# A change to a kernel

A Trainium2 kernel in raw Bass. Each change is traced through the code before it is run; then its result is given, and at the end why.

## The inputs

From the reference program:

~~~python
kernel_name = 'mk_macaron_d1_jaxref_r8_19b785'
_drawn_inputs = setup_inputs
def setup_inputs(seed: int=0):
    np.random.seed(seed)
    _w = jnp.asarray
    def _L0_attn_setup():
        import jax, jax.numpy as jnp
        from jax import lax
        import numpy as np
        D_MODEL, D_INNER, D_STATE, D_CONV, DT_RANK = (128, 256, 16, 4, 64)
        B, L = (2, 128)
        key = jax.random.key(seed)
        ks = jax.random.split(key, 10)
        s = lambda *sh: 1.0 / np.sqrt(sh[0])
        return {'x': jax.random.normal(ks[0], (B, L, D_MODEL), jnp.float32), 'W_in': jax.random.normal(ks[1], (D_MODEL, 2 * D_INNER), jnp.float32) * s(D_MODEL), 'conv_w': jax.random.normal(ks[2], (D_INNER, D_CONV), jnp.float32) * s(D_CONV), 'conv_b': jax.random.normal(ks[3], (D_INNER,), jnp.float32) * 0.1, 'W_x': jax.random.normal(ks[4], (D_INNER, DT_RANK + 2 * D_STATE), jnp.float32) * s(D_INNER), 'W_dt': jax.random.normal(ks[5], (DT_RANK, D_INNER), jnp.float32) * s(DT_RANK), 'b_dt': jax.random.uniform(ks[6], (D_INNER,), jnp.float32, -4.0, -2.0), 'A_log': jnp.log(jnp.broadcast_to(jnp.arange(1, D_STATE + 1, dtype=jnp.float32), (D_INNER, D_STATE))), 'D_param': jnp.ones((D_INNER,), jnp.float32), 'W_out': jax.random.normal(ks[7], (D_INNER, D_MODEL), jnp.float32) * s(D_INNER)}
    _L0_attn_in = _L0_attn_setup()
    def _L0_ffn_setup():
        import jax, jax.numpy as jnp
        import numpy as np
        B, S, H = (2, 128, 128)
        E, F = (8, 512)
        GATE_TEMP = 0.1
        key = jax.random.key(seed)
        ks = jax.random.split(key, 6)
        s_h = 1.0 / np.sqrt(H)
        s_f = 1.0 / np.sqrt(F)
        return {'hidden_states': jax.random.normal(ks[0], (B, S, H), dtype=jnp.float32), 'w_router': jax.random.normal(ks[1], (H, E), dtype=jnp.float32) * s_h, 'w_gating': jax.random.normal(ks[2], (H, E), dtype=jnp.float32) * s_h, 'w_gate': jax.random.normal(ks[3], (E, H, F), dtype=jnp.float32) * s_h, 'w_up': jax.random.normal(ks[4], (E, H, F), dtype=jnp.float32) * s_h, 'w_down': jax.random.normal(ks[5], (E, F, H), dtype=jnp.float32) * s_f}
    _L0_ffn_in = _L0_ffn_setup()
    _d = {'L0_attn_x': _L0_attn_in['x'], 'L0_attn_W_in': _L0_attn_in['W_in'], 'L0_attn_conv_w': _L0_attn_in['conv_w'], 'L0_attn_conv_b': _L0_attn_in['conv_b'], 'L0_attn_W_x': _L0_attn_in['W_x'], 'L0_attn_W_dt': _L0_attn_in['W_dt'], 'L0_attn_b_dt': _L0_attn_in['b_dt'], 'L0_attn_A_log': _L0_attn_in['A_log'], 'L0_attn_D_param': _L0_attn_in['D_param'], 'L0_attn_W_out': _L0_attn_in['W_out'], 'L0_ffn_w_router': _L0_ffn_in['w_router'], 'L0_ffn_w_gating': _L0_ffn_in['w_gating'], 'L0_ffn_w_gate': _L0_ffn_in['w_gate'], 'L0_ffn_w_up': _L0_ffn_in['w_up'], 'L0_ffn_w_down': _L0_ffn_in['w_down']}
    _x0 = _d['L0_attn_x']
    _d['L0_attn_x'] = jax.random.normal(jax.random.fold_in(jax.random.key(seed), 1), (4, 1024, 128), dtype=_x0.dtype)
    del _x0
    return _d
def setup_inputs(seed=0):
    import zlib
    import numpy as np
    out = dict(_drawn_inputs(seed))
    spreads = {'L0_attn_D_param': (1.0, 0.2)}
    factors = {}
    for name, (base, spread) in spreads.items():
        noise = np.random.default_rng([zlib.crc32(name.encode()), seed]).standard_normal(out[name].shape)
        drawn = base * np.exp(spread * noise) if base else spread * noise
        out[name] = jnp.asarray(drawn.astype(out[name].dtype))
    for name, factor in factors.items():
        out[name] = (out[name] * factor).astype(out[name].dtype)
    return out
~~~

## The kernel

This version passes the check below. Parts that the changes do not touch are left out, as marked.

~~~python
from contextlib import ExitStack
import numpy as np
import concourse.bass as bass
from concourse import mybir
ALU = mybir.AluOpType
ACT = mybir.ActivationFunctionType
AX = mybir.AxisListType
F32 = mybir.dt.float32
F32R = mybir.dt.float32r
P = 128
T = 512
NT = 8
SUB = T // P
E = 8
FC = 4
SLOTS = E * FC
NS = 16
RT = 64
LAG = 2
NH = LAG + 2
XR = 5
NA = 3
NG = 3
NB = 4 - NG
CR = 3
HR = 4
BR = 3
EPS_LN = 1e-5
EPS_CW = 1e-9
ORDER = [(0, 0), (0, 1), (0, 2), (0, 3), (1, 0), (0, 4), (1, 1), (0, 5), (1, 2), (0, 6), (1, 3), (0, 7), (1, 4), (1, 5), (1, 6), (1, 7)]
NPOS = len(ORDER)
POSITION = {kt: p for p, kt in enumerate(ORDER)}
PREP = 8
LOADR = 7
LATE = 24
LEAD = 2.8
HELD = 3.4
BURST = 2
def timetable():
    steps = []
    clock = {"pe": 0.0, "v": 0.0, "a": 0.0, "p": 0.0}
    free = [(0.0, b, None) for b in range(NB)]
    def step(*what, after=0.0, **work):
        steps.append(what)
        for e, c in work.items():
            clock[e] = after = max(clock[e], after) + c
        return after
    def give(b, sem, value, at):
        free.append((at, b, (sem, value)))
        free.sort(key=lambda f: f[0])
    def until(at):
        while clock["pe"] < at:
            yield False
    def until_v(at):
        while max(clock["v"], clock["pe"]) < at:
            yield False
    def take():
        while not free or free[0][0] > clock["pe"]:
            yield False
        return free.pop(0)[1:]
    ln = {"lock": False}
    xn = {"by": None, "lock": False}
    rm = {"by": (), "lock": False}
    x1, x2, ready, scanned = {}, {}, {}, {}
    acc_done, prepared = set(), set()
    norms = [0]
    def norm(b, what, rows=False):
        while ln["lock"]:
            yield False
        ln["lock"] = True
        q = norms[0]
        norms[0] += 1
        at = step("ln_stats", q, b, what, v=2.2, p=1.1)
        yield from until_v(at + .3)
        while xn["lock"]:
            yield False
        xn["lock"] = True
        at = step("ln_x", q, b, xn["by"], after=at, v=.2, a=2.0)
        ln["lock"] = False
        yield from until(at + 0.7)
        while rows and rm["lock"]:
            yield False
        if rows:
            rm["lock"] = True
        bk = yield from take()
        at = step("ln_t", q, bk, pe=.6)
        xn["by"] = ("m_tr", q + 1)
        xn["lock"] = False
        return q, bk[0], at
    def prep(p):
        kind, t = ORDER[p]
        q, b, at = yield from norm(t % XR, ("x", t) if kind == 0 else ("x2", t))
        at = step("p_xf", p, q, b, after=at, a=.6)
        give(b, "a_xf", p + 1, at)
        yield True
        step("p_xh", p, after=at, a=.62, p=1.3)
        yield from until(at)
        bk = yield from take()
        at = step("p_logits", p, bk, pe=1.5)
        yield "logits"
        yield from until_v(at)
        at = step("p_max", p, bk[0], after=at, v=.5)
        give(bk[0], "v_sub", p + 1, at)
        yield True
        at = step("p_exp", p, after=at, a=3.0)
        yield from until_v(at)
        at = step("p_norm", p, after=at, v=.6)
        yield True
        step("p_sum", p, v=.6)
        yield True
        step("p_cw", p, v=.4)
        yield True
        step("p_ct", p, v=.2)
        weights["laid"] = p + 1
        weight_loads()
    weights = {"laid": 0, "next": 0, "used": 0}
    def weight_loads():
        while weights["next"] < min(weights["laid"] * E, weights["used"] + CR):
            step("cw_load", weights["next"])
            weights["next"] += 1
    def weigh(g):
        at = step("acc", g, after=clock["pe"], v=.7, p=1.4)
        weights["used"] = g + 1
        weight_loads()
        return at
    def tail(p):
        kind, t = ORDER[p]
        at = weigh(p * E + E - 1)
        acc_done.add(p)
        yield from until(at + 1.0)
        bk = yield from take()
        at = step("acc_t", p, bk, pe=.6)
        yield from until_v(at)
        at = step("acc_add", p, bk[0], after=at, v=.7)
        give(bk[0], "v_x1", p + 1, at)
        if kind == 0:
            x1[t] = at
    def before(t):
        while rm["lock"]:
            yield False
        q, b, at = yield from norm(t % XR, ("x1", t), rows=True)
        at = step("b_xn", t, q, b, rm["by"], after=at, a=.6, v=.8)
        give(b, "v_rm", t + 1, at)
        yield from until(at)
        for j in range(4):
            bk = yield from take()
            at = step("b_in", t, j, bk, pe=.7, a=1.2 if j < 2 else .6)
            give(bk[0], "a_win", 4 * t + j + 1, at)
            if j < 2:
                win_at = at
            yield True
        yield from until_v(win_at)
        step("b_halo", t, v=.2)
        for q in range(3):
            for j in range(2):
                at = step("b_conv", t, q, j, v=.75)
                yield True
        for j in range(2):
            at = step("b_silu", t, j, after=at, a=1.3, p=1.3)
            yield True
        yield from until(at)
        bk = yield from take()
        at = step("b_x", t, bk, pe=1.4, a=1.2, v=.7)
        give(bk[0], "v_bc", t + 1, at)
        step("bc_store", t)
        stored.add(t)
        yield from until(at)
        for j in range(2):
            bk = yield from take()
            at = step("b_dt", t, j, bk, pe=.47, a=1.4)
            give(bk[0], "a_relu", 2 * t + j + 1, at)
            yield True
        rm["by"] = (("m_wt", 2 * t + 2),)
        rm["lock"] = False
        at = step("b_soft", t, after=at, a=4.8)
        yield True
        at = step("b_dx", t, after=at, p=4.2)
        yield from until(at)
        at = step("b_y", t, after=at, a=1.3)
        ready[t] = at
        yield True
    decayed, loaded = [0], [0]
    stored = set()
    decay_at = {}
    y_at = [0.0, 0.0]
    def decay(m):
        at = step("s_da", m, a=2.6 + 1.45 * BURST)
        for k in range(BURST):
            decay_at[m + k] = at
        decayed[0] = m + BURST
    def bc_loads(upto):
        while loaded[0] < upto and loaded[0] // NS in stored:
            step("bc_load", loaded[0])
            loaded[0] += 1
    def scans(t):
        def enter(n):
            step("s_b", t, n, v=1.21)
        if decayed[0] == t * NS:
            decay(t * NS)
        bc_loads(t * NS + BR)
        for n in range(2):
            enter(n)
            yield True
        for n in range(NS):
            m = t * NS + n
            for j in range(2):
                at = step("s_scan", t, n, j, after=decay_at[m], v=1.3)
                yield True
            if decayed[0] < NT * NS and decayed[0] + BURST <= m + 1 + NA and (n + 1 + BURST <= NS or t + 1 in ready):
                decay(decayed[0])
            at = step("s_hc", t, n, v=1.3)
            bc_loads(m + 1 + BR)
            for j in range(2):
                clock["p"] = max(clock["p"], at, y_at[j]) + .9
                y_at[j] = clock["p"] + 5.5
            yield True
            if n + 2 < NS:
                enter(n + 2)
                yield True
        scanned[t] = y_at[1]
    def closing(t):
        yield from until_v(scanned[t])
        at = step("s_yz", t, v=1.25)
        yield True
        while rm["lock"]:
            yield False
        at = step("s_split", t, rm["by"], after=at, a=1.3, p=2.6)
        rm["lock"] = True
        yield from until(at + 1.5)
        bk = yield from take()
        at = step("s_out", t, bk, pe=4.5)
        rm["by"] = (("m_wo", t + 1),)
        rm["lock"] = False
        yield from until_v(at)
        at = step("s_add", t, bk[0], after=at, v=.7)
        give(bk[0], "v_x2", t + 1, at)
        x2[t] = at
    def run(gen):
        for _ in gen:
            clock["pe"] += .2
    streams = {}
    begun = {"before": 0, "scans": 0, "closing": 0}
    def advance(k):
        if k not in streams:
            return None
        w = next(streams[k], "end")
        if w == "end":
            del streams[k]
        return w
    def mamba_streams():
        t = begun["closing"]
        if "closing" not in streams and t < NT and t in scanned:
            streams["closing"] = closing(t)
            begun["closing"] += 1
        t = begun["scans"]
        if "scans" not in streams and t < NT and t in ready and ready[t] < clock["pe"]:
            streams["scans"] = scans(t)
            begun["scans"] += 1
        t = begun["before"]
        if "before" not in streams and t < NT and t in x1 and t <= begun["scans"]:
            streams["before"] = before(t)
            begun["before"] += 1
    turn = [0]
    def side(but=None):
        mamba_streams()
        for k in ("tail", "prep", "closing"):
            while k != but and advance(k) is True:
                pass
        turn[0] += 1
        if "scans" in streams and turn[0] % 3 == 0:
            advance("before")
        fill(clock["pe"] + LEAD + 1.0)
    def fill(at):
        while clock["v"] + 1.0 < at:
            mamba_streams()
            if advance("scans") is not True and advance("before") is not True:
                break
    def finish(k):
        while k in streams:
            advance(k)
            if k in streams:
                side(k)
                clock["pe"] += .3
    opening = prep(0)
    while next(opening) != "logits":
        clock["pe"] += .2
    step("w_split", 0, a=1.3, v=1.4)
    sil_at = {}
    for i in range(2):
        at = step("first_g", i, pe=.7)
        sil_at[i] = step("silu", i, after=at, a=.6)
    run(opening)
    total = NPOS * SLOTS
    nd = 0
    for i in range(total):
        p, r = divmod(i, SLOTS)
        clock["pe"] = max(clock["pe"], clock["v"] - HELD)
        if i + 1 < total and i:
            at = step("first_g", i + 1, pe=.7)
            step("silu", i + 1, after=at, a=.6)
            sil_at[i + 1] = clock["a"]
            side()
        fill(sil_at[i])
        step("first", i, pe=.7)
        clock["v"] = max(clock["v"], clock["pe"], sil_at[i]) + .7
        side()
        if i >= LAG:
            step("down", i - LAG, pe=.86)
            nd += 1
            if nd % SLOTS == 0:
# ... lines 311 to 341 left out
    def __init__(self, engine):
        self.engine, self.passed = engine, {}
    def wait_ge(self, sem, value):
        if self.passed.get(id(sem), 0) < value:
            self.passed[id(sem)] = value
            self.engine.wait_ge(sem, value)
def macaron_program(nc, x, W_in, conv_w, conv_b, W_x, W_dt, b_dt, A_log, D_param, W_out,
# ... lines 349 to 352 left out
    with ExitStack() as ctx:
        def sb(name, shape, dt=F32):
            return ctx.enter_context(nc.sbuf_tensor(name, shape, dt))
        WG = sb("WG", [P, 2, E, T], F32R)
        WU = sb("WU", [P, 2, E, T], F32R)
        WD = sb("WD", [P, E, FC, P])
        WI = sb("WI", [P, 2, T], F32R)
        WX = sb("WX", [P, 2, 2, 96], F32R)
        WT = sb("WT", [P, 2, 256], F32R)
        WO = sb("WO", [P, 2, 2, P], F32R)
        WR = sb("WR", [P, 16])
        CON = sb("CON", [P, P])
# ... lines 365 to 369 left out
        XT = sb("XT", [P, XR, SUB, P])
        XN = sb("XN", [P, SUB, P])
        XF = sb("XF", [P, T])
        XH = sb("XH", [P, 2, 2, T], F32R)
        CWB = sb("CWB", [P, CR, T])
        YE = sb("YE", [P, 2, T])
        ACC = sb("ACC", [P, T])
        HB = sb("HB", [P, NH, T])
# ... lines 378 to 384 left out
        mx = sb("mx", [P, SUB, 2])
        zz = sb("zz", [P, SUB, 2])
        pq = sb("pq", [P, SUB, E])
        sm = sb("sm", [P, SUB])
        cwt = sb("cwt", [P, SUB * E])
        BCD = nc.dram_tensor("BCD", [2, 2, NS, T], F32).ap()
        CWD = nc.dram_tensor("CWD", [2, E, T], F32).ap()
        RM = sb("RM", [P, 4, T], F32R)
        DTI = RM[:, 3, :]
        BC = sb("BC", [P, T])
        BCB = sb("BCB", [P, BR, 2, T])
        XS = sb("XS", [P, 2, 2, T + 4])
        HT = sb("HT", [P, 2, 3])
        SZ = sb("SZ", [P, 2, 2, T])
        Y = sb("Y", [P, 2, 2, T])
        DX = sb("DX", [P, 2, 2, T])
        DA = sb("DA", [P, NA, 2, T])
        HS = sb("HS", [P, HR, 2, T])
        car = sb("car", [P, 2, NS])
        PS = ctx.enter_context(nc.psum_tensor("PS", [P, 8, T], F32))
        ident = CON[:, 0:P]
        S = {}
        for n in ("c_small c_con c_acc c_y0 c_y1 c_bcd c_cwd o_x init w_hi w_lo dv "
                  "m_g m_u m_dn m_tr m_lg m_tz m_win m_wx m_wt m_wo "
                  "a_sil a_xn a_xf a_xh a_exp a_neg a_rmh a_win a_tap a_yc a_ych a_dbl a_abs a_relu a_sexp a_soft a_yd a_da a_yh "
                  "v_h v_ve v_nm v_sub v_norm v_cw v_ye v_x1 v_mset v_rm v_halo v_cv v_bc v_db v_sc v_hc v_yz v_x2 "
                  "p_acc p_rs p_xl p_ycl p_dt p_dx p_yl").split():
            S[n] = ctx.enter_context(nc.semaphore(n))
        for b in range(CR):
            S[f"c_cwb{b}"] = ctx.enter_context(nc.semaphore(f"c_cwb{b}"))
        for b in range(BR):
            S[f"c_bc{b}"] = ctx.enter_context(nc.semaphore(f"c_bc{b}"))
        for t in range(NT):
            S[f"c_x{t}"] = ctx.enter_context(nc.semaphore(f"c_x{t}"))
        for e in range(E):
            for k in "gud":
                S[f"c_w{k}{e}"] = ctx.enter_context(nc.semaphore(f"c_w{k}{e}"))
        NCON, NSMALL = 3, 13
        def f32(ap):
            return ap.bitcast(F32)
        def bank(b):
            return PS[:, NG + 4 + b, :]
        stI = DA[:, 0, 0, :]
# ... lines 428 to 430 left out
        def stage(e, k):
            return (HS[:, 0, k, :], HS[:, 1, k, :], HS[:, 2, k, :], DX[:, 1, k, :])[e % 4]
        def gate(i):
            return PS[:, i % NG, :]
        def up(i):
            return PS[:, NG + i % 2, :]
        def expert(g):
            return PS[:, NG + 2 + g % 2, :]
        def wait_summed(eng, n):
            p, e = divmod(n, E - 1)
            if e == E - 2:
                eng.wait_ge(S["p_acc"], p + 1)
            else:
                eng.wait_ge(S["c_acc"], 16 * (p * (E - 2) + e + 1))
        def wait_count(eng, at):
            if at is not None:
                eng.wait_ge(S[at[0]], at[1])
        def wait_x(eng, what):
            kind, t = what
            if kind == "x":
                eng.wait_ge(S[f"c_x{t}"], 16)
            elif kind == "x1":
                eng.wait_ge(S["v_x1"], POSITION[0, t] + 1)
            else:
                eng.wait_ge(S["v_x2"], t + 1)
# ... lines 456 to 459 left out
            def w_load(e):
                if e >= 4:
                    wt.wait_ge(S["w_lo"], 2 * (e - 4) + 1)
                sy.dma_start(stage(e, 0), w_gate[e]).then_inc(S[f"c_wg{e}"], 16)
                if e >= 4:
                    wt.wait_ge(S["w_lo"], 2 * (e - 4) + 2)
                sy.dma_start(stage(e, 1), w_up[e]).then_inc(S[f"c_wu{e}"], 16)
                sy.dma_start(WD[:, e, :, :], w_down[e].rearrange("(c p) n -> p c n", p=P)).then_inc(S[f"c_wd{e}"], 16)
# ... lines 468 to 530 left out
        def _(pe):
            wt = Waits(pe)
            def three(o, w, m, sem, first=True, last=True):
                pe.matmul(o, w[0], m[0], start=first, stop=False)
                pe.matmul(o, w[0], m[1], start=False, stop=False)
                z = pe.matmul(o, w[1], m[0], start=False, stop=last)
                if sem:
                    z.then_inc(S[sem], 1)
            for s in steps:
# ... lines 540 to 548 left out
                elif k == "p_logits":
# ... lines 550 to 552 left out
                    for j in range(SUB):
                        z = pe.matmul(bank(b)[:, j * 16:j * 16 + 16], XF[:, j * P:(j + 1) * P], WR[:, :],
                                      start=True, stop=True)
                    z.then_inc(S["m_lg"], 1)
                elif k == "first_g":
                    i = s[1]
                    p, r = divmod(i, SLOTS)
                    e, c = divmod(r, FC)
                    wt.wait_ge(S["w_lo"], 2 * e + 1)
                    wt.wait_ge(S["a_xh"], p + 1)
                    wt.wait_ge(S["p_xl"], p + 1)
                    if i >= NG:
                        wt.wait_ge(S["a_sil"], i - NG + 1)
                    cols = slice(c * P, (c + 1) * P)
                    three(gate(i), (WG[:, 0, e, cols], WG[:, 1, e, cols]), (XH[:, p % 2, 0, :], XH[:, p % 2, 1, :]), "m_g")
                elif k == "first":
# ... lines 569 to 571 left out
                    wt.wait_ge(S["w_lo"], 2 * e + 2)
                    wt.wait_ge(S["a_xh"], p + 1)
                    wt.wait_ge(S["p_xl"], p + 1)
                    if i >= 2:
# ... lines 576 to 578 left out
                elif k == "down":
# ... lines 580 to 586 left out
                    wt.wait_ge(S["v_h"], i + 1)
                    pe.matmul(expert(g), WD[:, e, c, :], HB[:, i % NH, :], start=c == 0, stop=c == FC - 1).then_inc(S["m_dn"], 1)
                elif k == "acc_t":
                    _, p, (b, at) = s
                    wait_count(wt, at)
                    wt.wait_ge(S["p_acc"], p + 1)
                    for j in range(SUB):
                        z = pe.transpose(bank(b)[:, j * P:(j + 1) * P], ACC[:, j * P:(j + 1) * P], ident)
                    z.then_inc(S["m_tz"], 1)
                elif k == "b_in":
                    _, t, j, (b, at) = s
                    wait_count(wt, at)
                    wt.wait_ge(S["a_rmh"], t + 1)
                    wt.wait_ge(S["v_rm"], t + 1)
                    wt.wait_ge(S["v_mset"], 1)
                    cols = slice(j * P, (j + 1) * P)
                    three(bank(b), (WI[:, 0, cols], WI[:, 1, cols]), (RM[:, 0, :], RM[:, 1, :]), "m_win")
                elif k == "b_x":
                    _, t, (b, at) = s
                    wait_count(wt, at)
                    wt.wait_ge(S["a_ych"], 2 * t + 2)
                    wt.wait_ge(S["p_ycl"], 2 * t + 2)
                    for j in range(2):
                        three(bank(b)[0:96, :], (WX[:, j, 0, :], WX[:, j, 1, :]), (RM[:, 2 * j, :], RM[:, 2 * j + 1, :]),
                              "m_wx" if j else None, first=j == 0, last=j == 1)
                elif k == "b_dt":
                    _, t, j, (b, at) = s
                    wait_count(wt, at)
                    wt.wait_ge(S["a_dbl"], 2 * t + 1)
                    wt.wait_ge(S["v_bc"], t + 1)
                    pe.matmul(bank(b), WT[:, 0, j * P:(j + 1) * P], DTI, start=True, stop=False)
                    pe.matmul(bank(b), WT[:, 1, j * P:(j + 1) * P], DTI, start=False, stop=True).then_inc(S["m_wt"], 1)
                elif k == "s_out":
                    _, t, (b, at) = s
                    wait_count(wt, at)
                    wt.wait_ge(S["a_yh"], 2 * t + 2)
                    wt.wait_ge(S["p_yl"], 2 * t + 2)
                    for s4 in range(SUB):
                        rows = slice(s4 * P, (s4 + 1) * P)
                        for j in range(2):
                            yh, yl = RM[:, 2 * j, rows], RM[:, 2 * j + 1, rows]
                            pe.matmul(bank(b)[:, rows], yh, WO[:, j, 0, :], start=j == 0, stop=False)
                            pe.matmul(bank(b)[:, rows], yl, WO[:, j, 0, :], start=False, stop=False)
                            z = pe.matmul(bank(b)[:, rows], yh, WO[:, j, 1, :], start=False, stop=j == 1)
                    z.then_inc(S["m_wo"], 1)
        @block.vector
        def _(v):
            wt = Waits(v)
            v.memset(mhalf[:, :], -0.5).then_inc(S["init"], 1)
            dv = 0
            def own(z):
                nonlocal dv
                z.then_inc(S["dv"], 1)
                dv += 1
            for s in steps:
                k = s[0]
                if k == "ln_stats":
# ... lines 644 to 653 left out
                    if q:
                        wt.wait_ge(S["p_rs"], q)
                    v.tensor_scalar(ve[:, :], mv[:, :, 1], EPS_LN, None, ALU.add).then_inc(S["v_ve"], 1)
                elif k == "ln_x":
                    q = s[1]
                    wt.wait_ge(S["p_rs"], q + 1)
                    if q:
                        wt.wait_ge(S["a_xn"], q)
                    v.scalar_tensor_tensor(out=nm[:, :], in0=mv[:, :, 0], scalar=-1.0, in1=rs[:, :], op0=ALU.mult,
                                           op1=ALU.mult).then_inc(S["v_nm"], 1)
                elif k == "p_max":
                    _, p, b = s
                    l4 = bank(b)[:, 0:SUB * 16].rearrange("p (j g e) -> p j g e", j=SUB, g=2)
                    wt.wait_ge(S["m_lg"], p + 1)
                    own(v.tensor_reduce(mx[:, :, :], l4, AX.X, ALU.max))
                    wt.wait_ge(S["dv"], dv)
                    v.tensor_tensor(lg[:, :, :, :], l4, mx[:, :, :].unsqueeze(3).broadcast_to([P, SUB, 2, E]),
                                    ALU.subtract).then_inc(S["v_sub"], 1)
                elif k == "p_norm":
                    p = s[1]
                    wt.wait_ge(S["a_exp"], p + 1)
                    own(v.tensor_reduce(zz[:, :, :], lg[:, :, :, :], AX.X, ALU.add))
                    wt.wait_ge(S["dv"], dv)
# ... lines 677 to 712 left out
                elif k == "first":
                    i = s[1]
                    H = HB[:, i % NH, :]
# ... lines 716 to 718 left out
                elif k == "acc_add":
                    _, p, b = s
                    X = XT[:, ORDER[p][1] % XR, :, :].rearrange("p j d -> p (j d)")
                    wt.wait_ge(S["m_tz"], p + 1)
                    v.tensor_tensor(X, X, bank(b), ALU.add).then_inc(S["v_x1"], 1)
                elif k == "w_split":
                    e = s[1]
# ... lines 726 to 729 left out
                elif k == "set":
# ... lines 731 to 738 left out
                    else:
                        wt.wait_ge(S["a_neg"], 1)
                        v.tensor_scalar(aneg[:, :, :], aneg[:, :, :], -1.0, None, ALU.mult).then_inc(S["v_mset"], 1)
                elif k == "b_xn":
                    _, t, q, b, at = s
                    xs = XS[:, t % 2, :, :]
                    wt.wait_ge(S["a_rmh"], t + 1)
                    wt.wait_ge(S["m_tr"], q + 1)
                    v.tensor_tensor(RM[:, 1, :], bank(b), f32(RM[:, 0, :]), ALU.subtract).then_inc(S["v_rm"], 1)
                    if t >= 2:
                        wt.wait_ge(S["a_da"], (t - 1) * NS)
                    if t % 2 == 0:
                        v.memset(xs[:, :, 0:3], 0.0).then_inc(S["v_halo"], 1)
# ... lines 752 to 754 left out
                elif k == "b_halo":
                    t = s[1]
                    wt.wait_ge(S["a_win"], 4 * t + 2)
                    wt.wait_ge(S["v_halo"], 2 * t + 1)
                    v.tensor_copy(HT[:, :, :], XS[:, t % 2, :, T:T + 3]).then_inc(S["v_halo"], 1)
                elif k == "b_conv":
                    _, t, q, j = s
                    xs, y = XS[:, t % 2, j, :], Y[:, t % 2, j, :]
                    if q == 0:
                        wt.wait_ge(S["a_tap"], 2 * t + j + 1)
                    else:
                        wt.wait_ge(S["v_cv"], 6 * t + 2 * (q - 1) + j + 1)
                    v.scalar_tensor_tensor(out=y, in0=xs[:, q:q + T], scalar=cw_t[:, j, q:q + 1], in1=y, op0=ALU.mult,
                                           op1=ALU.add).then_inc(S["v_cv"], 1)
                elif k == "b_x":
                    _, t, (b, at) = s
                    wt.wait_ge(S["a_dbl"], 2 * t + 2)
                    v.tensor_tensor(DTI[RT:2 * RT, :], bank(b)[0:RT, :], f32(DTI[0:RT, :]), ALU.subtract).then_inc(S["v_bc"], 1)
                elif k == "s_b":
                    _, t, n = s
                    m = t * NS + n
                    wt.wait_ge(S[f"c_bc{m % BR}"], 16 * (m // BR + 1))
                    wt.wait_ge(S["p_dx"], t + 1)
                    if m >= HR:
                        for j in range(2):
# ... lines 780 to 782 left out
                elif k == "s_scan":
                    _, t, n, j = s
                    m = t * NS + n
                    wt.wait_ge(S["v_db"], m + 1)
                    wt.wait_ge(S["a_da"], m + 1)
                    if t % 2 and n == 0:
                        wt.wait_ge(S["v_hc"], t * NS)
                    H = HS[:, m % HR, j, :]
                    v.tensor_tensor_scan(H, DA[:, m % NA, j, :], H, car[:, j, n:n + 1] if t % 2 else 0.0,
                                         ALU.mult, ALU.add).then_inc(S["v_sc"], 1)
                elif k == "s_hc":
                    _, t, n = s
                    m = t * NS + n
                    H = HS[:, m % HR, :, :]
# ... lines 797 to 802 left out
                elif k == "s_yz":
                    t = s[1]
                    y = Y[:, t % 2, :, :]
                    for j in range(2):
                        wt.wait_ge(S[f"c_y{j}"], 16 * NS * (t + 1))
                    wt.wait_ge(S["a_win"], 4 * t + 4)
                    v.tensor_tensor(y, y, SZ[:, t % 2, :, :], ALU.mult).then_inc(S["v_yz"], 1)
                elif k == "s_add":
                    _, t, b = s
                    X = XT[:, t % XR, :, :].rearrange("p j d -> p (j d)")
                    wt.wait_ge(S["m_wo"], t + 1)
                    v.tensor_tensor(X, X, bank(b), ALU.add).then_inc(S["v_x2"], 1)
        @block.scalar
        def _(a):
            wt = Waits(a)
            for s in steps:
                k = s[0]
                if k == "w_split":
                    e = s[1]
                    for kk, W in enumerate((WG, WU)):
                        wt.wait_ge(S[f"c_w{'gu'[kk]}{e}"], 16)
                        a.activation(W[:, 0, e, :], stage(e, kk), ACT.Copy).then_inc(S["w_hi"], 1)
                elif k == "ln_x":
                    _, q, b, at = s
                    wt.wait_ge(S["v_nm"], q + 1)
                    wait_count(wt, at)
                    for j in range(SUB):
                        z = a.activation(XN[:, j, :], XT[:, b, j, :], ACT.Identity, bias=nm[:, j:j + 1], scale=rs[:, j:j + 1])
                    z.then_inc(S["a_xn"], 1)
                elif k == "p_xf":
                    _, p, q, b = s
                    wt.wait_ge(S["m_tr"], q + 1)
                    if p:
                        wt.wait_ge(S["m_lg"], p)
                        wt.wait_ge(S["p_xl"], p)
                    a.activation(XF[:, :], bank(b), ACT.Copy).then_inc(S["a_xf"], 1)
                elif k == "p_xh":
                    p = s[1]
                    wt.wait_ge(S["a_xf"], p + 1)
                    if p >= 2:
                        wt.wait_ge(S["m_u"], (p - 1) * SLOTS)
                    a.activation(XH[:, p % 2, 0, :], XF[:, :], ACT.Copy).then_inc(S["a_xh"], 1)
                elif k == "p_exp":
                    p = s[1]
                    wt.wait_ge(S["v_sub"], p + 1)
                    a.activation(lg[:, :, 0, :], lg[:, :, 0, :], ACT.Exp)
                    a.activation(lg[:, :, 1, :], lg[:, :, 1, :], ACT.Exp, scale=10.0).then_inc(S["a_exp"], 1)
                elif k == "silu":
                    i = s[1]
                    if i >= NH:
                        wt.wait_ge(S["m_dn"], i - NH + 1)
                    wt.wait_ge(S["m_g"], i + 1)
                    a.activation(HB[:, i % NH, :], gate(i), ACT.Silu).then_inc(S["a_sil"], 1)
                elif k == "set" and s[1] == 4:
                    wt.wait_ge(S["c_small"], 16 * NSMALL)
                    a.activation(aneg[:, :, :], aneg[:, :, :], ACT.Exp).then_inc(S["a_neg"], 1)
                elif k == "b_xn":
                    _, t, q, b, at = s
                    wt.wait_ge(S["m_tr"], q + 1)
                    for earlier in at:
                        wait_count(wt, earlier)
                    a.activation(RM[:, 0, :], bank(b), ACT.Copy).then_inc(S["a_rmh"], 1)
                elif k == "b_in":
                    _, t, j, (b, at) = s
                    wt.wait_ge(S["m_win"], 4 * t + j + 1)
                    if j < 2:
                        if t >= 2:
                            wt.wait_ge(S["a_da"], (t - 1) * NS)
                            wt.wait_ge(S["p_yl"], 2 * (t - 1))
                            wt.wait_ge(S["a_yh"], 2 * (t - 1))
                        wt.wait_ge(S["v_mset"], 1)
                        a.activation(Y[:, t % 2, j, :], bank(b), ACT.Identity, scale=cw_t[:, j, 3:4]).then_inc(S["a_tap"], 1)
                        a.activation(XS[:, t % 2, j, 3:3 + T], bank(b), ACT.Copy).then_inc(S["a_win"], 1)
                    else:
                        if t >= 2:
                            wt.wait_ge(S["v_yz"], t - 1)
                        a.activation(SZ[:, t % 2, j - 2, :], bank(b), ACT.Silu).then_inc(S["a_win"], 1)
                elif k == "b_silu":
                    _, t, j = s
                    y = Y[:, t % 2, j, :]
                    wt.wait_ge(S["v_cv"], 6 * t + 4 + j + 1)
                    a.activation(y, y, ACT.Silu, bias=cb_t[:, j:j + 1]).then_inc(S["a_yc"], 1)
                    wt.wait_ge(S["a_yc"], 2 * t + j + 1)
                    wt.wait_ge(S["m_win"], 4 * t + 4)
                    a.activation(RM[:, 2 * j, :], y, ACT.Copy).then_inc(S["a_ych"], 1)
                elif k == "b_x":
                    _, t, (b, at) = s
                    wt.wait_ge(S["m_wx"], t + 1)
                    if t:
                        wt.wait_ge(S["c_bcd"], 16 * t)
                    a.activation(DTI[0:RT, :], bank(b)[0:RT, :], ACT.Copy).then_inc(S["a_dbl"], 1)
                    a.activation(BC[64:96, :], bank(b)[64:96, :], ACT.Copy).then_inc(S["a_dbl"], 1)
                elif k == "b_dt":
                    _, t, j, (b, at) = s
                    wt.wait_ge(S["m_wt"], 2 * t + j + 1)
                    wt.wait_ge(S["v_cv"], 6 * t + 6)
                    if t >= 2:
                        wt.wait_ge(S["v_db"], (t - 1) * NS)
                    a.activation(DX[:, t % 2, j, :], bank(b), ACT.Abs, bias=bdt_t[:, j:j + 1]).then_inc(S["a_abs"], 1)
                    a.activation(XS[:, t % 2, j, 3:3 + T], bank(b), ACT.Relu, bias=bdt_t[:, j:j + 1]).then_inc(S["a_relu"], 1)
                elif k == "b_soft":
                    t = s[1]
                    dx = DX[:, t % 2, :, :]
                    wt.wait_ge(S["a_abs"], 2 * t + 2)
                    a.preload_act_table_set("natural_log_exp_and_others")
                    a.activation(dx, dx, ACT.Exp, scale=-1.0).then_inc(S["a_sexp"], 1)
                    wt.wait_ge(S["a_sexp"], t + 1)
                    a.activation(dx, dx, ACT.Ln, bias=1.0).then_inc(S["a_soft"], 1)
                elif k == "b_y":
                    t = s[1]
                    wt.wait_ge(S["p_dx"], t + 1)
                    for j in range(2):
                        y = Y[:, t % 2, j, :]
                        z = a.activation(y, y, ACT.Copy, scale=d_t[:, j:j + 1])
                    z.then_inc(S["a_yd"], 1)
                elif k == "s_da":
                    wt.wait_ge(S["v_mset"], 1)
                    for m in range(s[1], s[1] + BURST):
# ... lines 921 to 924 left out
                        for j in range(2):
                            z = a.activation(DA[:, m % NA, j, :], XS[:, t % 2, j, 3:3 + T], ACT.Exp, scale=aneg[:, j, n:n + 1])
                        z.then_inc(S["a_da"], 1)
                elif k == "s_split":
                    _, t, at = s
                    wt.wait_ge(S["v_yz"], t + 1)
                    for earlier in at:
                        wait_count(wt, earlier)
                    for j in range(2):
                        a.activation(RM[:, 2 * j, :], Y[:, t % 2, j, :], ACT.Copy).then_inc(S["a_yh"], 1)
        @block.gpsimd
        def _(gp):
            wt = Waits(gp)
            for s in steps:
                k = s[0]
                if k == "ln_stats":
                    _, q, b, what = s
                    wt.wait_ge(S["v_ve"], q + 1)
                    wt.wait_ge(S["init"], 1)
                    if q:
                        wt.wait_ge(S["a_xn"], q)
                    gp.tensor_tensor(rs[:, :], ve[:, :], mhalf[:, :], ALU.pow).then_inc(S["p_rs"], 1)
                elif k == "p_xh":
                    p = s[1]
                    wt.wait_ge(S["a_xh"], p + 1)
                    gp.tensor_tensor(XH[:, p % 2, 1, :], XF[:, :], f32(XH[:, p % 2, 0, :]), ALU.subtract).then_inc(S["p_xl"], 1)
                elif k == "acc":
                    g = s[1]
                    p, e = divmod(g, E)
                    if e:
                        n = p * (E - 1) + e - 1
                        wt.wait_ge(S["v_ye"], g + 1)
                        if e > 1:
                            wt.wait_ge(S["c_acc"], 16 * (p * (E - 2) + e - 1))
                        if e < E - 1:
                            gp.dma_start(ACC[:, :], YE[:, n % 2, :], accum_op=ALU.add).then_inc(S["c_acc"], 16)
                        else:
                            gp.tensor_tensor(ACC[:, :], ACC[:, :], YE[:, n % 2, :], ALU.add).then_inc(S["p_acc"], 1)
                elif k == "b_silu":
                    _, t, j = s
                    wt.wait_ge(S["a_ych"], 2 * t + j + 1)
                    gp.tensor_tensor(RM[:, 2 * j + 1, :], Y[:, t % 2, j, :], f32(RM[:, 2 * j, :]), ALU.subtract).then_inc(S["p_ycl"], 1)
                elif k == "b_dx":
                    t = s[1]
                    dt = XS[:, t % 2, :, 3:3 + T]
                    wt.wait_ge(S["a_soft"], t + 1)
                    wt.wait_ge(S["a_relu"], 2 * t + 2)
                    gp.tensor_tensor(dt, dt, DX[:, t % 2, :, :], ALU.add).then_inc(S["p_dt"], 1)
                    wt.wait_ge(S["p_dt"], t + 1)
                    gp.tensor_tensor(DX[:, t % 2, :, :], XS[:, t % 2, :, 3:3 + T], Y[:, t % 2, :, :], ALU.mult).then_inc(S["p_dx"], 1)
                elif k == "s_hc":
                    _, t, n = s
                    m = t * NS + n
                    wt.wait_ge(S["v_hc"], m + 1)
                    if n == 0:
                        wt.wait_ge(S["a_yd"], t + 1)
                    for j in range(2):
                        if m:
                            wt.wait_ge(S[f"c_y{j}"], 16 * m)
                        gp.dma_start(Y[:, t % 2, j, :], HS[:, m % HR, j, :], accum_op=ALU.add).then_inc(S[f"c_y{j}"], 16)
                elif k == "s_split":
                    _, t, at = s
                    for j in range(2):
                        wt.wait_ge(S["a_yh"], 2 * t + j + 1)
                        gp.tensor_tensor(RM[:, 2 * j + 1, :], Y[:, t % 2, j, :], f32(RM[:, 2 * j, :]), ALU.subtract).then_inc(S["p_yl"], 1)
_INS = ['L0_attn_x', 'L0_attn_W_in', 'L0_attn_conv_w', 'L0_attn_conv_b', 'L0_attn_W_x', 'L0_attn_W_dt', 'L0_attn_b_dt',
        'L0_attn_A_log', 'L0_attn_D_param', 'L0_attn_W_out', 'L0_ffn_w_router', 'L0_ffn_w_gating', 'L0_ffn_w_gate',
        'L0_ffn_w_up', 'L0_ffn_w_down']
def _constants():
    return np.eye(P, dtype=np.float32)
def kernel(**inputs):
# ... lines 996 to 999 left out
    for name in _INS:
        a = np.ascontiguousarray(inputs[name])
        arrays[f"in_{name}_dram"] = a
        args.append(nc.dram_tensor(f"in_{name}_dram", a.shape, mybir.dt.from_np(a.dtype), kind="ExternalInput").ap())
    c = _constants()
    arrays["in_const_dram"] = c
    args.append(nc.dram_tensor("in_const_dram", c.shape, F32, kind="ExternalInput").ap())
    args.append(nc.dram_tensor("out_0_dram", (4, 1024, P), F32, kind="ExternalOutput").ap())
# ... lines 1008 to 1011 left out
~~~

## The check

Each version is built for the chip and then run in the instruction-level simulator with its race detector on. The run must end, and the outputs must be finite and agree with the reference within bounds. A version can fail by a data race, a semaphore race, a deadlock, NaN or inf, wrong values, a read of memory that it has not written, or a refusal by the build. The simulator fills memory that was never written with NaN and refuses most reads of bytes that still belong to an earlier tile.

## Change 1, to the kernel above

~~~diff
--- before.py
+++ after.py
@@ -17,10 +17,11 @@
 NS = 16
 RT = 64
 LAG = 2
-NH = LAG + 2
+AHEAD = 2
+NH = LAG + AHEAD + 1
 XR = 5
 NA = 3
-NG = 3
+NG = AHEAD + 1
 NB = 4 - NG
 CR = 3
 HR = 4
@@ -59,11 +60,15 @@
             yield False
         return free.pop(0)[1:]
     ln = {"lock": False}
-    xn = {"by": None, "lock": False}
+    xn = {"by": None, "lock": False, "at": 0.0}
     rm = {"by": (), "lock": False}
     x1, x2, ready, scanned = {}, {}, {}, {}
     acc_done, prepared = set(), set()
     norms = [0]
+    def rows_of_x():
+        while xn["lock"] or clock["pe"] < xn["at"]:
+            yield False
+        xn["lock"] = True
     def norm(b, what, rows=False):
         while ln["lock"]:
             yield False
@@ -72,20 +77,17 @@
         norms[0] += 1
         at = step("ln_stats", q, b, what, v=2.2, p=1.1)
         yield from until_v(at + .3)
-        while xn["lock"]:
-            yield False
-        xn["lock"] = True
-        at = step("ln_x", q, b, xn["by"], after=at, v=.2, a=2.0)
-        ln["lock"] = False
-        yield from until(at + 0.7)
         while rows and rm["lock"]:
             yield False
         if rows:
             rm["lock"] = True
+        yield from rows_of_x()
+        at = step("ln_x", q, b, xn["by"], after=at, v=.2, a=2.0)
+        ln["lock"] = False
+        yield from until(at + 0.7)
         bk = yield from take()
         at = step("ln_t", q, bk, pe=.6)
-        xn["by"] = ("m_tr", q + 1)
-        xn["lock"] = False
+        xn.update(by=("m_tr", q + 1), lock=False)
         return q, bk[0], at
     def prep(p):
         kind, t = ORDER[p]
@@ -136,8 +138,6 @@
         if kind == 0:
             x1[t] = at
     def before(t):
-        while rm["lock"]:
-            yield False
         q, b, at = yield from norm(t % XR, ("x1", t), rows=True)
         at = step("b_xn", t, q, b, rm["by"], after=at, a=.6, v=.8)
         give(b, "v_rm", t + 1, at)
@@ -159,10 +159,12 @@
             at = step("b_silu", t, j, after=at, a=1.3, p=1.3)
             yield True
         yield from until(at)
+        yield from rows_of_x()
         bk = yield from take()
-        at = step("b_x", t, bk, pe=1.4, a=1.2, v=.7)
+        at = step("b_x", t, bk, xn["by"], pe=1.4, a=1.2, v=.7)
         give(bk[0], "v_bc", t + 1, at)
         step("bc_store", t)
+        xn.update(by=("c_bcd", 16 * (t + 1)), lock=False, at=at + 2.0)
         stored.add(t)
         yield from until(at)
         for j in range(2):
@@ -227,10 +229,16 @@
         at = step("s_split", t, rm["by"], after=at, a=1.3, p=2.6)
         rm["lock"] = True
         yield from until(at + 1.5)
+        yield from rows_of_x()
         bk = yield from take()
-        at = step("s_out", t, bk, pe=4.5)
+        at = step("s_out", t, bk, xn["by"], pe=1.4, a=.6)
+        give(bk[0], "a_wo", t + 1, at)
         rm["by"] = (("m_wo", t + 1),)
         rm["lock"] = False
+        yield from until(at)
+        bk = yield from take()
+        at = step("s_tr", t, bk, pe=.6)
+        xn.update(by=("m_to", t + 1), lock=False)
         yield from until_v(at)
         at = step("s_add", t, bk[0], after=at, v=.7)
         give(bk[0], "v_x2", t + 1, at)
@@ -286,7 +294,7 @@
         clock["pe"] += .2
     step("w_split", 0, a=1.3, v=1.4)
     sil_at = {}
-    for i in range(2):
+    for i in range(AHEAD):
         at = step("first_g", i, pe=.7)
         sil_at[i] = step("silu", i, after=at, a=.6)
     run(opening)
@@ -295,10 +303,10 @@
     for i in range(total):
         p, r = divmod(i, SLOTS)
         clock["pe"] = max(clock["pe"], clock["v"] - HELD)
-        if i + 1 < total and i:
-            at = step("first_g", i + 1, pe=.7)
-            step("silu", i + 1, after=at, a=.6)
-            sil_at[i + 1] = clock["a"]
+        if i + AHEAD < total:
+            at = step("first_g", i + AHEAD, pe=.7)
+            step("silu", i + AHEAD, after=at, a=.6)
+            sil_at[i + AHEAD] = clock["a"]
             side()
         fill(sil_at[i])
         step("first", i, pe=.7)
@@ -391,7 +399,7 @@
         CWD = nc.dram_tensor("CWD", [2, E, T], F32).ap()
         RM = sb("RM", [P, 4, T], F32R)
         DTI = RM[:, 3, :]
-        BC = sb("BC", [P, T])
+        BC = XN[:, :, :].rearrange("p j d -> p (j d)")
         BCB = sb("BCB", [P, BR, 2, T])
         XS = sb("XS", [P, 2, 2, T + 4])
         HT = sb("HT", [P, 2, 3])
@@ -405,8 +413,8 @@
         ident = CON[:, 0:P]
         S = {}
         for n in ("c_small c_con c_acc c_y0 c_y1 c_bcd c_cwd o_x init w_hi w_lo dv "
-                  "m_g m_u m_dn m_tr m_lg m_tz m_win m_wx m_wt m_wo "
-                  "a_sil a_xn a_xf a_xh a_exp a_neg a_rmh a_win a_tap a_yc a_ych a_dbl a_abs a_relu a_sexp a_soft a_yd a_da a_yh "
+                  "m_g m_u m_dn m_tr m_lg m_tz m_win m_wx m_wt m_wo m_to "
+                  "a_sil a_xn a_xf a_xh a_exp a_neg a_rmh a_win a_tap a_yc a_ych a_dbl a_abs a_relu a_sexp a_soft a_yd a_da a_yh a_wo "
                   "v_h v_ve v_nm v_sub v_norm v_cw v_ye v_x1 v_mset v_rm v_halo v_cv v_bc v_db v_sc v_hc v_yz v_x2 "
                   "p_acc p_rs p_xl p_ycl p_dt p_dx p_yl").split():
             S[n] = ctx.enter_context(nc.semaphore(n))
@@ -602,7 +610,7 @@
                     cols = slice(j * P, (j + 1) * P)
                     three(bank(b), (WI[:, 0, cols], WI[:, 1, cols]), (RM[:, 0, :], RM[:, 1, :]), "m_win")
                 elif k == "b_x":
-                    _, t, (b, at) = s
+                    _, t, (b, at), by = s
                     wait_count(wt, at)
                     wt.wait_ge(S["a_ych"], 2 * t + 2)
                     wt.wait_ge(S["p_ycl"], 2 * t + 2)
@@ -617,18 +625,20 @@
                     pe.matmul(bank(b), WT[:, 0, j * P:(j + 1) * P], DTI, start=True, stop=False)
                     pe.matmul(bank(b), WT[:, 1, j * P:(j + 1) * P], DTI, start=False, stop=True).then_inc(S["m_wt"], 1)
                 elif k == "s_out":
-                    _, t, (b, at) = s
+                    _, t, (b, at), by = s
                     wait_count(wt, at)
                     wt.wait_ge(S["a_yh"], 2 * t + 2)
                     wt.wait_ge(S["p_yl"], 2 * t + 2)
-                    for s4 in range(SUB):
-                        rows = slice(s4 * P, (s4 + 1) * P)
-                        for j in range(2):
-                            yh, yl = RM[:, 2 * j, rows], RM[:, 2 * j + 1, rows]
-                            pe.matmul(bank(b)[:, rows], yh, WO[:, j, 0, :], start=j == 0, stop=False)
-                            pe.matmul(bank(b)[:, rows], yl, WO[:, j, 0, :], start=False, stop=False)
-                            z = pe.matmul(bank(b)[:, rows], yh, WO[:, j, 1, :], start=False, stop=j == 1)
-                    z.then_inc(S["m_wo"], 1)
+                    for j in range(2):
+                        three(bank(b), (WO[:, j, 0, :], WO[:, j, 1, :]), (RM[:, 2 * j, :], RM[:, 2 * j + 1, :]),
+                              "m_wo" if j else None, first=j == 0, last=j == 1)
+                elif k == "s_tr":
+                    _, t, (b, at) = s
+                    wait_count(wt, at)
+                    wt.wait_ge(S["a_wo"], t + 1)
+                    for j in range(SUB):
+                        z = pe.transpose(bank(b)[:, j * P:(j + 1) * P], XN[:, j, :], ident)
+                    z.then_inc(S["m_to"], 1)
         @block.vector
         def _(v):
             wt = Waits(v)
@@ -767,7 +777,7 @@
                     v.scalar_tensor_tensor(out=y, in0=xs[:, q:q + T], scalar=cw_t[:, j, q:q + 1], in1=y, op0=ALU.mult,
                                            op1=ALU.add).then_inc(S["v_cv"], 1)
                 elif k == "b_x":
-                    _, t, (b, at) = s
+                    _, t, (b, at), by = s
                     wt.wait_ge(S["a_dbl"], 2 * t + 2)
                     v.tensor_tensor(DTI[RT:2 * RT, :], bank(b)[0:RT, :], f32(DTI[0:RT, :]), ALU.subtract).then_inc(S["v_bc"], 1)
                 elif k == "s_b":
@@ -810,7 +820,7 @@
                 elif k == "s_add":
                     _, t, b = s
                     X = XT[:, t % XR, :, :].rearrange("p j d -> p (j d)")
-                    wt.wait_ge(S["m_wo"], t + 1)
+                    wt.wait_ge(S["m_to"], t + 1)
                     v.tensor_tensor(X, X, bank(b), ALU.add).then_inc(S["v_x2"], 1)
         @block.scalar
         def _(a):
@@ -886,10 +896,9 @@
                     wt.wait_ge(S["m_win"], 4 * t + 4)
                     a.activation(RM[:, 2 * j, :], y, ACT.Copy).then_inc(S["a_ych"], 1)
                 elif k == "b_x":
-                    _, t, (b, at) = s
+                    _, t, (b, at), by = s
                     wt.wait_ge(S["m_wx"], t + 1)
-                    if t:
-                        wt.wait_ge(S["c_bcd"], 16 * t)
+                    wait_count(wt, by)
                     a.activation(DTI[0:RT, :], bank(b)[0:RT, :], ACT.Copy).then_inc(S["a_dbl"], 1)
                     a.activation(BC[64:96, :], bank(b)[64:96, :], ACT.Copy).then_inc(S["a_dbl"], 1)
                 elif k == "b_dt":
@@ -932,6 +941,11 @@
                         wait_count(wt, earlier)
                     for j in range(2):
                         a.activation(RM[:, 2 * j, :], Y[:, t % 2, j, :], ACT.Copy).then_inc(S["a_yh"], 1)
+                elif k == "s_out":
+                    _, t, (b, at), by = s
+                    wt.wait_ge(S["m_wo"], t + 1)
+                    wait_count(wt, by)
+                    a.activation(XN[:, :, :].rearrange("p j d -> p (j d)"), bank(b), ACT.Copy).then_inc(S["a_wo"], 1)
         @block.gpsimd
         def _(gp):
             wt = Waits(gp)
~~~

### Trace

1. Hunks in order.
 - `AHEAD = 2`, `NH = LAG + AHEAD + 1` = 5 (was 4), `NG` = 3 as before: HB gets one more slot.
 - `xn` gains `at`, and `rows_of_x()` takes the XN lock.
 - `norm`: the rm lock moves from after `ln_x` to before it.
 - `before`: its opening `while rm["lock"]` goes.
 - `b_x` takes the XN lock and passes `xn["by"]`.
 - `closing`: `s_out` gives its bank on `a_wo`, and a new `s_tr` follows with `m_to`.
 - Loop: `first_g`/`silu` run two ahead.
 - `BC` becomes a view of XN.
 - PE: `s_out` is reshaped and `s_tr` added. V: `s_add` waits on `m_to`. ACT: `b_x` swaps its `c_bcd` wait for `by`, and the `s_out` copy is added.

2. Space: HB grows by 512*4 = 2048 bytes per partition and BC gives back 2048. Net zero. PSUM: 3 gate + 2 up + 2 expert + `NB = 1` = 8 banks, so `bank(0)` is bank 7.

3. HB ring. Iteration i emits first_g and silu i+2, first i, down i-2; live indices i-2..i+2 are five slots. `silu` waits `m_dn >= i - NH + 1`: for index 5 that is 1, so down 0 is finished and slot 0 free; down 0 is emitted in iteration 2, and silu 5 in iteration 3. At i = 511 nothing is issued ahead. `first_g` index 3 waits `a_sil >= 1`, so gate bank 0 has been read. The preamble emits 0 and 1, and iteration 0 emits 2. Closed.

4. The new `s_out` arithmetic. `three(bank(b), (WO[:, j, 0, :], WO[:, j, 1, :]), (RM[:, 2*j], RM[:, 2*j+1]))` gives WO_j^T @ y, i.e. [128 d, 512 tokens], one full bank, start only at j = 0 and stop only at j = 1. The three products match the old ones. ACT copies it to XN as [d, 512]; `s_tr` transposes each 128-column block to [token, d] at columns j*128, the layout that `s_add` adds into X. Operands: PE reads SBUF and writes PSUM, ACT reads PSUM and writes fp32 SBUF. Legal.

5. Bank 7 across `s_out`/`s_tr`. The ACT copy waits `m_wo`; the bank is given on `a_wo` t+1; the next taker waits on that through `wait_count`. `s_tr` also waits `a_wo` directly. `s_add` waits `m_to` and the bank is given on `v_x2`. No collision.

6. XN shared by three users. Writers are all on ACT: `ln_x`, `b_x`, the `s_out` copy. Each waits on `by` of the last user: `m_tr`, `c_bcd` 16*(t+1), or `m_to`. Is the removed `c_bcd 16*t` wait lost? The next XN user after b_x(t), at the latest before(t+1)'s ln_x, waits it on ACT, ahead of b_x(t+1). The `bc_store` body is left out, as are lines 428 to 430, so any other use of BC there cannot be judged. The old wait implies 16 per tile. Closed as far as printed.

7. The moved rm lock. What does it protect beyond RM? In `b_in`, j < 2, ACT for t >= 2 waits `p_yl >= 2*(t-1)` and `a_yh >= 2*(t-1)`. Those counts come from `s_split` of tiles 0..t-2. So s_split(t-2) must precede b_in(t, 0) in the step list, since ACT runs both in list order and its queue is strict FIFO by the Trainium skill's TensorE page. `closing(t-2)` emits `s_split` only after `while rm["lock"]` clears, and `before(t)` holds rm from `norm` until after `b_dt`. So the question is whether before(t) can take rm before closing(t-2) does.

8. When do they start? `mamba_streams` starts closing(t-2) once t-2 is in `scanned`, scans(t-1) in the same call (ready[t-1] is long past), and then before(t), because `t <= begun["scans"]` now holds and x1[t] exists well ahead by ORDER. Nothing requires closing(t-2) to have reached its split. Both begin together.

9. Times, with A the V clock after the last `s_hc` of scans(t-2). There p moves to about A+0.9 and A+1.8, so `scanned` = y_at[1] is about A+7.3. closing waits `until_v(A+7.3)`, then emits s_yz and takes rm.
 before(t), first advanced at V = A+x with x up to about one slot (2.3): `ln_stats` sets v to A+x+2.2 and p to about A+x+3.3, then `until_v` to A+x+3.6. In the new code rm is taken right there. before is advanced every third `side`, about once per slot. V moves about 1.7 to 2.5 per slot, so the second or third advance passes, at V about A+x+4 to A+x+6. That is below A+7.3 for most x.

10. The same count on the old order: after until_v came `ln_x` with a=2.0, then `until(at + 0.7)` on the PE clock, which trails V by about 3, and only then rm. That puts rm near V = A+x+9 or later, after closing. The earlier code's order rested on this delay; the diff removes it.

11. Consequence at one such t in 2..7: before(t) holds rm and emits ln_x, ln_t, b_xn, then b_in(t,0). closing(t-2) emits s_yz and yields at `while rm["lock"]`. s_split(t-2) is appended only after b_dt(t,1). On ACT, b_in(t,0) waits `p_yl`/`a_yh >= 2*(t-1)` while only 2*(t-2) increments lie ahead of it; the missing `a_yh` ones sit behind it on the same queue, and Pool's missing `p_yl` ones wait for those. ACT stops, and PE and V stop behind it.

12. Could something delay before(t) long enough? The ln lock held by a `prep` would, but it is held only for stretches of some positions, and the order must come out right for six tiles. Generator locks themselves: order is ln, rm, xn, bank, with no reverse nesting, so the timetable terminates.

13. Weighing: arithmetic, XN hand-over, bank 7 and the HB ring close. The fault is the order of s_split(t-2) against b_in(t,0), which no printed line enforces and which the estimated clocks now turn round. It depends on approximate timetable arithmetic, so some doubt remains. The forecast is a deadlock on ACT.

Verdict before the run: it deadlocks (chance of passing: 33 in 100).

### Result

The version deadlocked.

~~~text
DeadlockException: Deadlock detected!
simulate(): machine quiescent with 41 timeline(s) still parked — deadlock:
  core 0 I-11273: parked on SemWait { wait: SyncWait { sync_type: semaphore, id: 167, ant_name: Some("p_yl"), wait_mode: sem_ge_imm, wait_value: Some(2), wait_reg: None }, receive_overhead_ns: 4 }
  core 0 I-13502: parked on SemWait { wait: SyncWait { sync_type: semaphore, id: 158, ant_name: Some("v_hc"), wait_mode: sem_ge_imm, wait_value: Some(19), wait_reg: None }, receive_overhead_ns: 8 }
  core 0 I-1998: parked on SemWait { wait: SyncWait { sync_type: semaphore, id: 130, ant_name: Some("a_win"), wait_mode: sem_ge_imm, wait_value: Some(9), wait_reg: None }, receive_overhead_ns: 29 }
~~~

## Trying a fix

Step 11 found it, at t = 2: ACT's `p_yl` wait for 2 is b_in(2,0). PE's `a_win` 9 is that bank's next taker; Pool's `v_hc` 19 is `s_hc` of m = 18. Only three of 41 timelines are shown. Tile t must follow s_split(t-2).

~~~diff
--- before.py
+++ after.py
@@ -65,4 +65,5 @@
     x1, x2, ready, scanned = {}, {}, {}, {}
     acc_done, prepared = set(), set()
+    split = set()
     norms = [0]
     def rows_of_x():
@@ -228,4 +229,5 @@
             yield False
         at = step("s_split", t, rm["by"], after=at, a=1.3, p=2.6)
+        split.add(t)
         rm["lock"] = True
         yield from until(at + 1.5)
@@ -266,5 +268,5 @@
             begun["scans"] += 1
         t = begun["before"]
-        if "before" not in streams and t < NT and t in x1 and t <= begun["scans"]:
+        if "before" not in streams and t < NT and t in x1 and t <= begun["scans"] and (t < 2 or t - 2 in split):
             streams["before"] = before(t)
             begun["before"] += 1
~~~

`before(t)` starts only once `s_split` of t-2 is in the step list, so every `a_yh` and `p_yl` increment that `b_in` waits for lies ahead of it. `closing(t-2)` needs nothing from `before(t)`, so the generators still end. No space or semaphore count changes. The risk is the left-out driver lines meeting a later tile, or a hidden fault in the XN hand-over or past tile 2; both look less likely than a pass. Chance of passing: 77 in 100.

The patched version passed the check.

The run confirms the repair: the patched version passed the check, though it was not run on a chip. The patch cures the fault. It orders slightly more than the lock order asks for: `before(t)` as a whole now waits, `ln_stats` included, where only taking rm must wait for `s_split(t-2)`. The same condition at the rm wait in `norm` would serve as well, at the price of holding the `ln` lock meanwhile.

## Why change 1 failed

The list must put `s_split(t-2)` ahead of `b_in(t, 0)`: ACT takes its steps in list order, and `wt.wait_ge(S["p_yl"], 2 * (t - 1))` counts increments that need ACT's own `a_yh` copies. In the printed lines of the passing kernel only estimated time gave that order, since `ln_x` and `until(at + 0.7)` came before `norm` took the rm lock. A chip would hang too: the waits are the program's own, and the Trainium skill's TensorE page has the ScalarE queue as strict FIFO.

The trace in hindsight. Steps 7 and 11 decided it. The message fixes t = 2.

Step 9's "y_at[1] is about A+7.3" is proved only as a lower bound: `clock["p"] = max(clock["p"], at, y_at[j]) + .9` also carries the previous `y_at[j]`, which counts when `s_hc` steps come less than 6.4 apart on the V clock. A later value would only favour the fault.

Step 8's "ready[t-1] is long past" is likewise an estimate that no printed line enforces. Step 9's "about once per slot" and "1.7 to 2.5 per slot" are estimates resting partly on left-out loop lines, as is step 10's "A+x+9". The first result settles the doubt in steps 12 and 13 about which stream takes the lock first. The pass of the patched version bears out, as far as the check goes, the parts that step 13 called closed.

To carry over. When a build-time scheduler's lock is moved earlier, list every semaphore wait on an in-order engine whose producer is emitted under the same lock and, directly or through another engine's wait, needs a step of that same engine. Check that code, not estimated clocks, puts that step first.
